# A change to a kernel

A Trainium2 kernel in raw Bass. Each change is traced through the code before it is run; then its result is given, and at the end why.

## The inputs

From the reference program:

~~~python
kernel_name = 'mk_hybrid_d1_jaxref_r8_0cd0e3'
~~~

The reference program's inputs, by name, type and shape:

~~~text
L0_attn_a_x: float32 [4, 512, 128]
L0_attn_a_proj_w: float32 [2, 128, 512]
L0_attn_a_proj_b: float32 [2, 512]
L0_attn_a_reto_w: float32 [2, 128, 128]
L0_attn_a_reto_b: float32 [2, 128]
L0_attn_a_ln1_g: float32 [2, 128]
L0_attn_a_ln1_b: float32 [2, 128]
L0_attn_a_ln2_g: float32 [2, 128]
L0_attn_a_ln2_b: float32 [2, 128]
L0_attn_a_ffn1_w: float32 [2, 128, 512]
L0_attn_a_ffn1_b: float32 [2, 512]
L0_attn_a_ffn2_w: float32 [2, 512, 128]
L0_attn_a_ffn2_b: float32 [2, 128]
L0_attn_a_lnf_g: float32 [128]
L0_attn_a_lnf_b: float32 [128]
L0_attn_b_Wq: float32 [16, 128, 8]
L0_attn_b_Wk: float32 [16, 128, 8]
L0_attn_b_Wv: float32 [16, 128, 8]
L0_attn_b_Wo: float32 [128, 128]
L0_attn_b_bo: float32 [128]
L0_ffn_gate_w: float32 [128, 8]
L0_ffn_w1: float32 [8, 128, 512]
L0_ffn_w3: float32 [8, 128, 512]
L0_ffn_w2: float32 [8, 512, 128]
~~~

## The kernel

This version passes the check below. Parts that the changes do not touch are left out, as marked.

~~~python
from contextlib import ExitStack
import numpy as np
import concourse.bass as bass
from concourse import mybir
ALU = mybir.AluOpType
ACT = mybir.ActivationFunctionType
F32 = mybir.dt.float32
F32R = mybir.dt.float32r
BF16 = mybir.dt.bfloat16
I32 = mybir.dt.int32
AX_X = mybir.AxisListType.X
P = 128
D = 128
NT = 16
SEQ = 4
TPS = NT // SEQ
L = TPS * P
LAYERS = 2
# ... lines 19 to 39 left out
C_ONES = C_G128 + 1
# ... lines 41 to 60 left out
LN0, LNF, LNM1, LNC, LNM2 = 0, 2 * LAYERS + 1, 2 * LAYERS + 2, 2 * LAYERS + 3, 2 * LAYERS + 4
TURNED = [n for n in range(9) if n not in (LN0, LNF)]
# ... lines 63 to 83 left out
    for layer in range(LAYERS):
# ... lines 85 to 124 left out
def mixer_kernel(nc, a_x, a_const, a_decay, a_proj_w, a_proj_bc, a_kv_b, a_reto_w, a_reto_b, a_lng, a_lnb,
                 a_lnf, a_ffn1_w, a_ffn1_b, a_ffn2_w, a_ffn2_b, a_wqkv, a_wo, a_bo,
                 a_gate_w, a_w1, a_w3, a_w2, a_out):
    with ExitStack() as ctx:
# ... lines 129 to 132 left out
        def sem(name):
            return ctx.enter_context(nc.semaphore(name))
# ... lines 135 to 143 left out
        lnf = sb("lnf", [P, 2, D])
# ... lines 145 to 148 left out
        ffn2_b = sb("ffn2_b", [1, LAYERS, D])
# ... lines 150 to 158 left out
        X = sb("X", [P, NT, D])
        R = sb("R", [P, NT, D])
        xn = sb("xn", [P, NT, D])
# ... lines 162 to 181 left out
        qkt_att = R[:, 0:2 * TPS, :].rearrange("p (a i) n -> p a (i n)", a=2)
# ... lines 183 to 218 left out
        PB = ps("PB", [P, 2, 512])
        PC = ps("PC", [P, 2, 512])
# ... lines 221 to 224 left out
        ones_row = const[0:1, C_ONES:C_ONES + P]
# ... lines 226 to 229 left out
        in_ffn = sem("in_ffn")
# ... lines 231 to 233 left out
        out_done = sem("out_done")
        filled = sem("filled")
        stack_fill = sem("stack_fill")
        parts_out = sem("parts_out")
        st_in = (sem("st_ina"), sem("st_inb"))
        max_out = sem("max_out")
        max_in = sem("max_in")
        v_chain = sem("v_chain")
        p_chain = sem("p_chain")
        xn_ready = sem("xn_ready")
        stats_sb = sem("stats_sb")
        nrm_sb = sem("nrm_sb")
        xn_act = sem("xn_act")
        ring_ps = sem("ring_ps")
        ring_sb = sem("ring_sb")
        pair_ps = sem("pair_ps")
        pair_sb = (sem("pair_sba"), sem("pair_sbb"))
        xl_ready = sem("xl_ready")
        qt_sb = sem("qt_sb")
        q2_sb = sem("q2_sb")
        q3_sb = sem("q3_sb")
        qg_sb = sem("qg_sb")
        kv_ps = sem("kv_ps")
        kv_sb = sem("kv_sb")
        vp_sb = sem("vp_sb")
        kg_sb = sem("kg_sb")
        sc_ps = sem("sc_ps")
        pm_sb = sem("pm_sb")
        re_ps = sem("re_ps")
        rg_sb = sem("rg_sb")
        state_sb = sem("state_sb")
        ro_ps = sem("ro_ps")
        ro_up = sem("ro_up")
        f1_ps = sem("f1_ps")
# ... lines 268 to 273 stand in the diff
        lg_e = sem("lg_e")
        w_hi = sem("w_hi")
        w_lo = sem("w_lo")
        m1a_ps = sem("m1a_ps")
        m1_ps = sem("m1_ps")
        m1_si = sem("m1_si")
        m1_sb = sem("m1_sb")
        m2_ps = sem("m2_ps")
        m2_up = sem("m2_up")
        att_const = sem("att_const")
        va_sb = sem("va_sb")
        mx_sb = sem("mx_sb")
        ex_ps = sem("ex_ps")
        ex_sb = sem("ex_sb")
        av_ps = sem("av_ps")
        ao_raw = sem("ao_raw")
        in_ret_n, in_ffn_n, in_att_n = 5 * 16, 10 * 16, 2 * 16
        block = ctx.enter_context(nc.Block())
        A = LAYERS * SEQ
        def wait_ring(eng, *key):
            eng.wait_ge(ring_sb, RING[key] + 1)
        def wait_pair(eng, *key):
            eng.wait_ge(pair_sb[PAIR[key] % 2], PAIR[key] // 2 + 1)
        def wait_front(eng, what, c):
            if c >= A + 2:
                wait_pair(eng, what, c - A)
            else:
                wait_ring(eng, *front_key(what, c))
        @block.sync
        def _(sp):
            x_t = a_x.rearrange("(t p) d -> p t d", p=P)
            for s in range(SEQ):
                sp.dma_start(X[:, TPS * s:TPS * s + TPS, :], x_t[:, TPS * s:TPS * s + TPS, :]).then_inc(in_x[s], 16)
                if s == 0:
# ... lines 308 to 314 left out
            for b in range(2):
                for stack, fill in ((qst, zeros), (kst, ones)):
                    sp.dma_start(stack[KQ:KS, b, :].rearrange("r (h n) -> r h n", h=H),
                                 fill.unsqueeze(1).to_broadcast([KS - KQ, H, L])).then_inc(stack_fill, 16)
            sp.dma_start(decay[:, :, :], a_decay.rearrange("p (h n) -> p h n", h=H)).then_inc(in_decay, 16)
            sp.dma_start(reto_w[:, :, :], a_reto_w.rearrange("l d n -> d l n")).then_inc(in_ffn, 16)
            sp.dma_start(reto_b[:, :, :], a_reto_b.rearrange("(a l) n -> a l n", a=1)).then_inc(in_ffn, 16)
            sp.dma_start(lnf[:, :, :], a_lnf.partition_broadcast(P)).then_inc(in_ffn, 16)
            sp.dma_start(ffn1_w, a_ffn1_w.rearrange("l d n -> d l n")).then_inc(in_ffn, 16)
            sp.dma_start(ffn1_b[:, :, :], a_ffn1_b.rearrange("p (l f) -> p l f", l=LAYERS)).then_inc(in_ffn, 16)
            for layer in range(LAYERS):
                sp.dma_start(ffn2_w[:, layer, :, :],
                             a_ffn2_w[layer].rearrange("(f p) n -> p f n", p=P)).then_inc(in_ffn, 16)
            sp.dma_start(ffn2_b[:, :, :], a_ffn2_b.rearrange("(a l) n -> a l n", a=1)).then_inc(in_ffn, 16)
            sp.dma_start(gate_w[:, :], a_gate_w).then_inc(in_ffn, 16)
            sp.dma_start(bo[:, :], a_bo.rearrange("(a n) -> a n", a=1)).then_inc(in_ffn, 16)
            def stacks(c):
# ... lines 332 to 340 left out
                if 2 <= c < LAYERS * SEQ + 2:
                    sp.wait_ge(sc_ps, 2 * TPS * (c - 1))
                if c >= LAYERS * SEQ + 2:
                    sp.wait_ge(ex_ps, NV * (c - 1 - LAYERS * SEQ))
                for u in range(NP3):
                    r = slice(NP3 * HD * u, NP3 * HD * (u + 1))
                    q = parts_dram[b, 0:NP3, 0].rearrange("i (k h) n -> i k (h n)", h=H)
                    k = parts_dram[b, u:u + NP3, 1].rearrange("i (k h) n -> i k (h n)", h=H)
                    sp.dma_start(qst[r, b, :], q).then_inc(st_in[b], 16)
                    sp.dma_start(kst[r, b, :], k).then_inc(st_in[b], 16)
                sp.dma_start(qst[KQ:KQ + NP3, b, :], qst[KQ + 8:KQ + 8 + NP3, b, :]).then_inc(st_in[b], 16)
            def expert_w13(m, e):
                n = m * E + e
                if n >= 2:
                    sp.wait_ge(w_lo, n - 1)
                    sp.wait_ge(w_hi, n - 1)
                sp.dma_start(w13[n % 2][:, 0, :], a_w1[e]).then_inc(in_w13[n % 2], 16)
                sp.dma_start(w13[n % 2][:, 1, :], a_w3[e]).then_inc(in_w13[n % 2], 16)
            def expert_w2(m, e):
                n = m * E + e
                if n >= 2:
                    sp.wait_ge(m2_ps, SEQ * (n - 1))
                sp.dma_start(w2[n % 2], a_w2[e].rearrange("(f p) d -> p f d", p=P)).then_inc(in_w2[n % 2], 16)
            def maxima(g):
                b = (g // NG) % 2
                o = (g % NG) * HG * L
                wait_pair(sp, "mx", g)
                if g >= 1:
                    sp.wait_ge(max_in, 16 * g)
                sp.dma_start(max_dram, mxT).then_inc(max_out, 16)
                sp.wait_ge(max_out, 16 * (g + 1))
                sp.dma_start(qst[KQ:KQ + NP3, b, o:o + HG * L], max_dram.rearrange("(i h) n -> i (h n)", h=HG)
                             ).then_inc(max_in, 16)
# ... lines 374 to 384 stand in the diff
            sp.dma_start(wqkv, a_wqkv.rearrange("c d n -> d c n")).then_inc(in_att, 16)
            sp.dma_start(wo, a_wo).then_inc(in_att, 16)
            for e in range(2, E):
                expert_w13(0, e)
                expert_w2(0, e)
            expert_w13(1, 0)
            expert_w13(1, 1)
            stacks(A)
            stacks(A + 1)
            expert_w2(1, 0)
            expert_w2(1, 1)
            for g in range(NG * SEQ):
                maxima(g)
                if g % NG == 0 and 1 <= g // NG < SEQ - 1:
                    stacks(A + g // NG + 1)
            for e in range(2, E):
                expert_w13(1, e)
                expert_w2(1, e)
            o_t = a_out.rearrange("(t p) d -> p t d", p=P)
            for s in range(SEQ):
                sp.wait_ge(m2_up, 2 * SEQ * E - SEQ + s + 1)
                sp.dma_start(o_t[:, TPS * s:TPS * s + TPS, :], X[:, TPS * s:TPS * s + TPS, :]).then_inc(out_done, 16)
            sp.wait_ge(out_done, 16 * SEQ)
        @block.gpsimd
        def _(pool):
            nc.gpsimd.memset(pm[0:KS - KQ, 0:2, 0:L // 2], 0.0).then_inc(filled, 1)
            pool.wait_ge(filled, 1)
            nc.gpsimd.memset(ones[0:NP3, :], 1.0).then_inc(filled, 1)
            pool.wait_ge(filled, 2)
            nc.gpsimd.memset(vp, 0.0)
            def first_rest(c):
                wait_front(pool, "k", c)
                nc.gpsimd.tensor_tensor(qkt_ret if c < A else qkt_att, qkf[:, :, :], qkp[:, 0, :, :],
                                        ALU.subtract).then_inc(qt_sb, 1)
            def second_rest(c):
                pool.wait_ge(q2_sb, c + 1)
                nc.gpsimd.tensor_tensor(qkp[:, 2, :, :], qkt_ret if c < A else qkt_att, qkp[:, 1, :, :],
                                        ALU.subtract).then_inc(q3_sb, 1)
            def part_rests(c):
                first_rest(c)
                second_rest(c)
            def link(ins):
                p_chain_n[0] += 1
                ins.then_inc(p_chain, 1)
                pool.wait_ge(p_chain, p_chain_n[0])
            p_chain_n = [0]
            def norm_factors(b):
                pool.wait_ge(stats_sb, b + 1)
                if b >= 1:
                    pool.wait_ge(xn_act, b)
                v, y, z, w = (nrm[:, k, :] for k in range(4))
                link(nc.gpsimd.tensor_scalar(v, mvr[:, b % 2, :, 1], EPS, None, ALU.add))
                link(nc.gpsimd.tensor_scalar(y.bitcast(I32), v.bitcast(I32), -0.5, float(0x5f3759df),
                                             ALU.mult, ALU.add))
                for _ in range(3):
                    link(nc.gpsimd.tensor_tensor(z, y, y, ALU.mult))
                    link(nc.gpsimd.tensor_tensor(z, z, v, ALU.mult))
                    link(nc.gpsimd.tensor_scalar(z, z, -0.5, 1.5, ALU.mult, ALU.add))
                    link(nc.gpsimd.tensor_tensor(y, y, z, ALU.mult))
                link(nc.gpsimd.tensor_tensor(w, y, mvr[:, b % 2, :, 0], ALU.mult))
                nc.gpsimd.tensor_scalar(w, w, -1.0, None, ALU.mult).then_inc(nrm_sb, 1)
            def decay_k(g):
                pool.wait_ge(kv_sb, g + 1)
                if g >= 2:
                    pool.wait_ge(re_ps, g - 1)
                nc.gpsimd.tensor_copy(
                    vp[:, g % 2, :, :].rearrange("p a (g r) -> p a g r", g=HG)[:, :, :, 0:HD],
# ... lines 452 to 457 stand in the diff
                wait_ring(pool, "turn", (LNM1, LNM2)[m], s)
                nc.gpsimd.tensor_tensor(xl[:, s * L:(s + 1) * L], xT[:, t % 2, :],
                                        xh[:, s * L:(s + 1) * L].bitcast(F32), ALU.subtract).then_inc(xl_ready, 1)
            def low_weights(n):
                pool.wait_ge(in_w13[n % 2], 32 * (n // 2 + 1))
                pool.wait_ge(w_hi, n + 1)
                if n >= 2:
                    pool.wait_ge(m1_ps, SEQ * FB * (n - 1))
                nc.gpsimd.tensor_tensor(w13l[:, n % 2, :, :], w13[n % 2],
                                        w13h[:, n % 2, :, :].bitcast(F32), ALU.subtract).then_inc(w_lo, 1)
            pool.wait_ge(in_const, 16)
            part_rests(0)
            for layer in range(LAYERS):
                for s in range(SEQ):
                    if s + 1 < SEQ:
                        first_rest(layer * SEQ + s + 1)
                    decay_k(layer * NT + s * TPS)
                    if s + 1 < SEQ:
                        second_rest(layer * SEQ + s + 1)
                    decay_k(layer * NT + s * TPS + 1)
                    if s >= 1:
                        norm_factors(layer * SEQ + s - 1)
                    for k in range(2, TPS):
                        decay_k(layer * NT + s * TPS + k)
# ... lines 482 to 487 stand in the diff
            nc.gpsimd.memset(va[:, :, :, :], 0.0).then_inc(va_zero, 1)
            pool.wait_ge(va_zero, 1)
            for j in range(TPS):
# ... lines 491 to 499 stand in the diff
                    part_rests(A)
                    part_rests(A + 1)
                    for s in range(2, SEQ):
                        part_rests(A + s)
        @block.vector
        def _(dve):
            chain = [0]
            def link(ins):
                chain[0] += 1
                ins.then_inc(v_chain, 1)
                dve.wait_ge(v_chain, chain[0])
            def bc(ap, shape, axis):
                return ap.unsqueeze(axis).to_broadcast(shape)
            def norm(n, s, src, out, count=1):
                tiles = count * TPS
                for k in range(tiles):
                    ins = nc.vector.bn_stats(st6[:, k, :], src[:, TPS * s + k, :])
                link(ins)
                for k in range(tiles):
                    ins = nc.vector.bn_aggr(mv[:, k, :], st6[:, k, :])
                link(ins)
                v, y, z = (rs[:, i, 0:tiles] for i in range(3))
                link(nc.vector.tensor_scalar(v, mv[:, 0:tiles, 1], EPS, None, ALU.add))
                link(nc.vector.tensor_scalar(y.bitcast(I32), v.bitcast(I32), -0.5, float(0x5f3759df),
                                             ALU.mult, ALU.add))
                for _ in range(3):
                    link(nc.vector.tensor_tensor(z, y, y, ALU.mult))
                    link(nc.vector.scalar_tensor_tensor(out=z, in0=z, scalar=-0.5, in1=v, op0=ALU.mult,
                                                        op1=ALU.mult))
                    link(nc.vector.scalar_tensor_tensor(out=y, in0=z, scalar=1.5, in1=y, op0=ALU.add,
                                                        op1=ALU.mult))
                for k in range(tiles):
                    t = TPS * s + k
                    ins = nc.vector.tensor_scalar(out[:, t, :], src[:, t, :], mv[:, k, 0:1], y[:, k:k + 1],
# ... lines 534 to 539 stand in the diff
                def keys_values(t):
                    g = layer * NT + t
                    dve.wait_ge(kv_ps, g + 1)
                    if g >= 2:
                        dve.wait_ge(re_ps, g - 1)
                        dve.wait_ge(kg_sb, g - 1)
                        dve.wait_ge(vp_sb, g - 1)
                    nc.vector.tensor_tensor(kvb[:, g % 2, :], PC[:, 0, 0:2 * D], kv_b[:, layer, :],
                                            ALU.add).then_inc(kv_sb, 1)
                def decay_q(s):
                    c = layer * SEQ + s
                    wait_front(dve, "q", c)
                    if c >= 2:
                        dve.wait_ge(re_ps, TPS * (c - 1))
                    nc.vector.tensor_tensor(
                        qgT[:, c % 2, :].rearrange("p (t n) -> p t n", t=TPS),
                        qkf[:, 0, :].rearrange("p (t n) -> p t n", t=TPS),
                        bc(const[:, C_GQ:C_GQ + P], [P, TPS, P], 1), ALU.mult).then_inc(qg_sb, 1)
                def decay_scores(t, u):
                    g = layer * NT + t
                    dve.wait_ge(sc_ps, 2 * g + u + 1)
                    src = PA if u == 0 else PB
                    nc.vector.tensor_tensor(pm[:, 2 * (g % 2) + u, :],
                                            src[:, :, :].rearrange("p b n -> p (b n)"),
                                            decay[:, 8 * u:8 * u + 8, :].rearrange("p h n -> p (h n)"),
                                            ALU.mult).then_inc(pm_sb, 1)
                def gate(t):
                    g = layer * NT + t
                    c = g // TPS
                    dve.wait_ge(re_ps, g + 1)
                    wait_ring(dve, "xo", layer, t // TPS)
                    if g >= 2:
                        dve.wait_ge(ro_ps, g - 1)
                    nc.vector.tensor_tensor(rgT[:, g % 2, :], PC[:, 1, 0:P],
                                            sxT[:, c % 2, (t % TPS) * P:(t % TPS + 1) * P],
                                            ALU.mult).then_inc(rg_sb, 1)
                    if t % TPS < TPS - 1:
                        link(nc.vector.tensor_tensor(dst[:, :], PC[:, 1, P:2 * P], const[:, C_BLK:C_BLK + P],
                                                     ALU.mult))
                        if t % TPS == 0:
                            ins = nc.vector.tensor_copy(state[:, g % 2, :], dst[:, :])
                        else:
                            ins = nc.vector.scalar_tensor_tensor(
                                out=state[:, g % 2, :], in0=state[:, (g - 1) % 2, :],
                                scalar=const[:, C_G128:C_G128 + 1], in1=dst[:, :], op0=ALU.mult, op1=ALU.add)
                        ins.then_inc(state_sb, 1)
                        dve.wait_ge(state_sb, c * (TPS - 1) + t % TPS + 1)
                def add_out(t):
                    g = layer * NT + t
                    dve.wait_ge(ro_ps, g + 1)
                    nc.vector.tensor_tensor(R[:, t, :], PC[:, 1, 0:D], R[:, t, :], ALU.add).then_inc(ro_up, 1)
                    dve.wait_ge(ro_up, g + 1)
                    ins = nc.vector.bn_stats(str_[:, t % TPS, :], R[:, t, :])
                    if t % TPS == TPS - 1:
                        link(ins)
                        c = g // TPS
                        if c >= 2:
                            dve.wait_ge(nrm_sb, c - 1)
                        for k in range(TPS):
                            ins = nc.vector.bn_aggr(mvr[:, c % 2, k, :], str_[:, k, :])
                        ins.then_inc(stats_sb, 1)
                decay_q(0)
                if layer == 0:
                    dve.wait_ge(in_x[2], 16)
                    dve.wait_ge(in_x[3], 16)
                    norm(LN0, 2, X, R, 2)
                    norm(1, 2, R, xn, 2)
                    dve.wait_ge(in_decay, 16)
                    dve.wait_ge(in_ffn, in_ffn_n)
                    dve.wait_ge(stack_fill, 4 * 16)
                for t in range(NT + 2):
                    if t < NT:
                        keys_values(t)
                        if t % TPS == 2 and t // TPS + 1 < SEQ:
                            decay_q(t // TPS + 1)
                        decay_scores(t, 0)
                    if t >= 2:
                        add_out(t - 2)
                    if t < NT:
                        decay_scores(t, 1)
# ... lines 620 to 642 stand in the diff
                wait_ring(dve, "router", m, s)
                link(nc.vector.tensor_reduce(lgm[:, :], lg[:, :, :], AX_X, ALU.max))
                nc.vector.tensor_tensor(lgd[:, :, :], lg[:, :, :], bc(lgm[:, :], [P, TPS, E], 2),
                                        ALU.subtract).then_inc(lg_d, 1)
                for k in range(TPS):
                    for o, op in ((cgt, ALU.is_gt), (cge, ALU.is_ge)):
                        ins = nc.vector.tensor_tensor(o[:, k, :, :], bc(lg[:, k, :], [P, E, E], 1),
                                                      bc(lg[:, k, :], [P, E, E], 2), op)
                link(ins)
                flat = cge.rearrange("p k a b -> p k (a b)")
                link(nc.vector.tensor_tensor(flat, flat, bc(const[:, C_TRI:C_TRI + E * E], [P, TPS, E * E], 1),
                                             ALU.mult))
                link(nc.vector.tensor_tensor(cgt, cgt, cge, ALU.max))
                nc.vector.tensor_reduce(rank[:, :, :], cgt, AX_X, ALU.add).then_inc(routed, 1)
                dve.wait_ge(routed, c + 1)
                dve.wait_ge(lg_e, c + 1)
                w = wi[:, TPS * s:TPS * s + TPS, :]
                link(nc.vector.scalar_tensor_tensor(out=w, in0=rank[:, :, :], scalar=2.0, in1=lge[:, :, :],
                                                    op0=ALU.is_lt, op1=ALU.mult))
                link(nc.vector.tensor_reduce(wsum[:, :], w, AX_X, ALU.add))
                link(nc.vector.reciprocal(wsum[:, :], wsum[:, :]))
                link(nc.vector.tensor_tensor(w, w, bc(wsum[:, :], [P, TPS, E], 2), ALU.mult))
            def round_weights(n):
                dve.wait_ge(in_w13[n % 2], 32 * (n // 2 + 1))
                if n >= 2:
                    dve.wait_ge(m1_ps, SEQ * FB * (n - 1))
                    dve.wait_ge(w_lo, n - 1)
                nc.vector.tensor_copy(w13h[:, n % 2, :, :], w13[n % 2]).then_inc(w_hi, 1)
            def experts(m):
                def add_expert(e, s):
                    b = (m * E + e) * SEQ + s
                    dve.wait_ge(m2_ps, b + 1)
                    if e >= 1:
                        dve.wait_ge(m2_up, b - SEQ + 1)
                    for k in range(TPS):
                        t = TPS * s + k
                        ins = nc.vector.scalar_tensor_tensor(
                            out=X[:, t, :], in0=PC[:, b % 2, k * D:(k + 1) * D], scalar=wi[:, t, e:e + 1],
                            in1=X[:, t, :], op0=ALU.mult, op1=ALU.add)
                    ins.then_inc(m2_up, 1)
                    if e == E - 1 and m == 0:
                        dve.wait_ge(m2_up, b + 1)
                        norm(LNC, s, X, xn)
                route(m, 0)
                prev = None
                for e in range(E):
                    for s in range(SEQ):
                        b = (m * E + e) * SEQ + s
                        for f in range(FB):
# ... lines 692 to 696 left out
                            nc.vector.tensor_tensor(hT[:, b % 2, f, :], silu_a[:, g % 2, :],
                                                    PB[:, g % 2, :], ALU.mult).then_inc(m1_sb, 1)
# ... lines 699 to 706 left out
            def attention():
# ... lines 708 to 724 left out
                def minus_max(g):
# ... lines 726 to 729 left out
                    link(nc.vector.tensor_scalar(mxb[:, :, 0, :], rmax[:, :, :], -1.0, None, ALU.mult))
                    link(nc.vector.scalar_tensor_tensor(out=mxr[:, :, :], in0=rmax[:, :, :], scalar=-1.0,
                                                        in1=mxb[:, :, 0, :], op0=ALU.mult, op1=ALU.subtract))
                    link(nc.vector.tensor_copy(mxb[:, :, 1, :], mxr[:, :, :]))
                    link(nc.vector.tensor_tensor(mxb[:, :, 2, :], mxr[:, :, :], mxb[:, :, 1, :], ALU.subtract))
# ... lines 735 to 737 left out
                def weigh(s, b):
# ... lines 739 to 741 left out
                    link(nc.vector.reciprocal(rden[:, b, :, :, :], o[:, :, :, HG * HD:HG * HD + HG]))
                    for c in range(2):
                        a = 2 * b + c
                        ins = nc.vector.tensor_tensor(
                            xn[:, TPS * s:TPS * s + TPS, HG * HD * a:HG * HD * (a + 1)].rearrange(
                                "p i (g k) -> p i g k", g=HG),
                            PA[:, n % 2, :].rearrange("p (i c g k) -> p i c g k", i=TPS, c=2, k=HD)[:, :, c, 0:HG, :],
                            bc(rden[:, b, :, c, :], [P, TPS, HG, HD], 3), ALU.mult)
                    ins.then_inc(pair_sb[n % 2], 1)
                def add_out(s):
                    n = PAIR[("wo", s)]
                    dve.wait_ge(pair_ps, n + 1)
                    r = slice(TPS * s, TPS * s + TPS)
                    nc.vector.tensor_tensor(X[:, r, :], PA[:, n % 2, :].rearrange("p (i n) -> p i n", i=TPS),
                                            X[:, r, :], ALU.add).then_inc(pair_sb[n % 2], 1)
                    wait_pair(dve, "wo", s)
                    norm(LNM2, s, X, xn)
# ... lines 759 to 780 left out
            for s in range(2):
                dve.wait_ge(in_x[s], 16)
                norm(LN0, s, X, R)
                norm(1, s, R, xn)
# ... lines 785 to 798 left out
        def _(act):
# ... lines 800 to 840 left out
                turn(n, s, ring("turn", n, s)).then_inc(ring_sb, 1)
            def logits(m, s):
                c = m * SEQ + s
                plain_turn((LNM1, LNM2)[m], s)
                src = ring("router", m, s)
                if c >= 1:
                    act.wait_ge(routed, c)
                nc.scalar.activation(lg[:, :, :].rearrange("p k e -> p (k e)"), src[:, 0:TPS * E],
                                     ACT.Copy).then_inc(ring_sb, 1)
            def exp_logits(m, s):
                act.wait_ge(lg_d, m * SEQ + s + 1)
                nc.scalar.activation(lge[:, :, :], lgd[:, :, :], ACT.Exp).then_inc(lg_e, 1)
            def normalize(layer, s):
                act.wait_ge(nrm_sb, layer * SEQ + s + 1)
                for k in range(TPS):
                    t = TPS * s + k
                    ins = nc.scalar.activation(xn[:, t, :], R[:, t, :], ACT.Identity, bias=nrm[:, 3, k:k + 1],
                                               scale=nrm[:, 1, k:k + 1])
                ins.then_inc(xn_act, 1)
            def retention(layer):
                for s in range(SEQ):
                    c = layer * SEQ + s
                    if s + 1 < SEQ:
                        front(c + 1)
                    else:
                        plain_turn(2 + 2 * layer, 0)
                    nc.scalar.activation(sxT[:, c % 2, :], ring("xo", layer, s), ACT.Silu,
                                         bias=proj_bc[:, layer, 3:4]).then_inc(ring_sb, 1)
                    if s >= 1:
                        normalize(layer, s - 1)
            def feed_forward(layer):
                for s in range(SEQ):
                    b = layer * SEQ + s
# ... lines 874 to 880 stand in the diff
                    if s == 0:
                        normalize(layer, SEQ - 1)
                    if s + 1 < SEQ:
                        plain_turn(2 + 2 * layer, s + 1)
                    elif layer + 1 < LAYERS:
                        front((layer + 1) * SEQ)
                    else:
                        logits(0, 0)
            def experts(m):
                exp_logits(m, 0)
                for e in range(E):
                    for s in range(SEQ):
                        for f in range(FB):
                            g = ((m * E + e) * SEQ + s) * FB + f
                            act.wait_ge(m1a_ps, g + 1)
                            if g >= 2:
                                act.wait_ge(m1_sb, g - 1)
                            nc.scalar.activation(silu_a[:, g % 2, :], PA[:, g % 2, :], ACT.Silu).then_inc(m1_si, 1)
                            if e == 0 and s + 1 < SEQ and f == 1:
                                logits(m, s + 1)
                        if e == 0 and s + 1 < SEQ:
                            exp_logits(m, s + 1)
                if m == 0:
                    front(A)
                    front(A + 1)
            def attention():
                def run(uses):
                    for use in uses:
                        what, s = use[:2]
                        if what in ("max", "tr", "wo"):
                            continue
                        n = PAIR[use]
                        act.wait_ge(pair_ps, n + 1)
# ... lines 914 to 936 left out
                def exps(s, v):
# ... lines 938 to 943 left out
                    nc.scalar.activation(pt[:, u % 4, :, 0:w], (PB, PC)[u % 2][:, :, 0:w], ACT.Exp,
# ... lines 945 to 967 left out
        def _(pe):
            mm = nc.tensor.matmul
# ... lines 970 to 979 left out
            def turns(n, s, bank):
# ... lines 981 to 984 left out
                for k in range(TPS):
                    ins = nc.tensor.transpose(bank[:, k * P:(k + 1) * P], xn[:, TPS * s + k, :], ident)
# ... lines 987 to 989 left out
            def channels(c, what, bank):
# ... lines 991 to 993 left out
                return mm(bank, w, xT[:, turn_no(*front_key("turn", c)[1:]) % 2, :], start=True, stop=True)
            def token_values(s, bank):
                wait_front(pe, "turn", A + s)
                x = xT[:, turn_no(LNC, s) % 2, :]
                for k in range(TPS):
                    ins = mm(bank[:, k * P:(k + 1) * P], x[:, k * P:(k + 1) * P], wqkv[:, 2, :], start=True,
# ... lines 1000 to 1008 left out
            def route(m, s):
                n = (LNM1, LNM2)[m]
                plain_turn(n, s)
                bank = ring("router", m, s)
                wait_ring(pe, "turn", n, s)
                for k in range(TPS):
                    ins = mm(bank[:, k * E:(k + 1) * E], xT[:, turn_no(n, s) % 2, k * P:(k + 1) * P], gate_w[:, :],
                             start=True, stop=True)
                ins.then_inc(ring_ps, 1)
            def retention(layer):
# ... lines 1019 to 1021 left out
                def gate_input(s):
                    x = xT[:, turn_no(1 + 2 * layer, s) % 2, :]
                    mm(ring("xo", layer, s), proj_w[:, layer, 3 * D:4 * D], x, start=True,
                       stop=True).then_inc(ring_ps, 1)
                def keys_values(t):
# ... lines 1027 to 1029 left out
                    mm(PC[:, 0, 0:2 * D], tile_x(t), proj_w[:, layer, D:3 * D], start=True,
                       stop=True).then_inc(kv_ps, 1)
                def scores(t, u):
# ... lines 1033 to 1037 left out
                    for h in range(8 * u, 8 * u + 8):
                        k = h % 8
                        o = h * L + (t % TPS) * P
                        ins = mm((PA, PB)[u][:, k // 4, (k % 4) * P:(k % 4 + 1) * P], kst[:, c, o:o + P],
                                 qst[:, c, o:o + P], start=True, stop=True)
                    ins.then_inc(sc_ps, 1)
                def retain(t):
# ... lines 1045 to 1056 left out
                    if not first:
                        pe.wait_ge(qg_sb, g // TPS + 1)
                        mm(PC[:, 1, 0:P], state[:, (g - 1) % 2, :],
                           qgT[:, (g // TPS) % 2, (t % TPS) * P:(t % TPS + 1) * P], start=True, stop=False,
                           skip_group_check=True)
                    for h in range(H):
                        a, k = divmod(h, HG)
                        ins = mm(PC[32 * a:32 * a + 32, 1, 0:P], vp[:, g % 2, a, 32 * k:32 * k + 32],
                                 pm[:, 2 * (g % 2) + h // 8, (h % 8) * P:(h % 8 + 1) * P],
                                 start=first and k == 0, stop=k == HG - 1, skip_group_check=True)
                    if t % TPS < TPS - 1:
                        ins = mm(PC[:, 1, P:2 * P], kg[:, g % 2, :], kvb[:, g % 2, D:2 * D], start=True, stop=True,
                                 skip_group_check=True)
                    ins.then_inc(re_ps, 1)
                def project_out(t):
# ... lines 1072 to 1077 left out
                        pe.wait_ge(ro_up, g)
                    mm(PC[:, 1, 0:D], rgT[:, g % 2, :], reto_w[:, layer, :], start=True, stop=False)
                    mm(PC[:, 1, 0:D], ones_row, reto_b[:, layer, :], start=False, stop=True).then_inc(ro_ps, 1)
                def ahead(s):
                    if s + 1 < SEQ:
                        front(layer * SEQ + s + 1)
                    else:
                        plain_turn(2 + 2 * layer, 0)
                ahead(0)
                for t in range(NT + 2):
                    if t < NT:
                        if t % TPS == 0:
                            gate_input(t // TPS)
                        keys_values(t)
                        scores(t, 0)
                    if t >= 2:
                        project_out(t - 2)
                    if t < NT:
                        scores(t, 1)
                    if 1 <= t < NT + 1:
                        retain(t - 1)
                    if t % TPS == TPS - 1 and t + 1 < NT:
                        ahead(t // TPS + 1)
            def feed_forward(layer):
                def up(s):
                    wait_ring(pe, "turn", 2 + 2 * layer, s)
                    x = xT[:, turn_no(2 + 2 * layer, s) % 2, :]
                    for f in range(FB):
                        g = (layer * SEQ + s) * FB + f
                        if g >= 4:
                            pe.wait_ge(f1_sb, g - 3)
                        mm((PA, PB)[f // 2][:, f % 2, :], ffn1_w[:, layer, f * P:(f + 1) * P], x, start=True,
                           stop=True).then_inc(f1_ps, 1)
# ... lines 1111 to 1125 stand in the diff
                for s in range(SEQ):
                    if s + 1 < SEQ:
                        plain_turn(2 + 2 * layer, s + 1)
                        up(s + 1)
                    elif layer + 1 < LAYERS:
                        front((layer + 1) * SEQ)
                    down(s)
# ... lines 1133 to 1139 stand in the diff
                    b = n * SEQ + s
                    pe.wait_ge(in_w2[n % 2], 16 * (n // 2 + 1))
                    pe.wait_ge(m1_sb, (b + 1) * FB)
                    if b >= 2:
                        pe.wait_ge(m2_up, b - 1)
                    for k in range(TPS):
                        for f in range(FB):
                            ins = mm(PC[:, b % 2, k * D:(k + 1) * D], hT[:, b % 2, f, k * P:(k + 1) * P],
                                     w2[n % 2][:, f, :], start=f == 0, stop=f == FB - 1)
                    ins.then_inc(m2_ps, 1)
                prev = None
                for e in range(E):
                    n = m * E + e
                    pe.wait_ge(w_hi, n + 1)
                    pe.wait_ge(w_lo, n + 1)
                    for s in range(SEQ):
                        if e == 0:
                            wait_ring(pe, "turn", (LNM1, LNM2)[m], s)
                            pe.wait_ge(xl_ready, m * SEQ + s + 1)
                        x = slice(s * L, (s + 1) * L)
                        for f in range(FB):
                            g = (n * SEQ + s) * FB + f
                            c = slice(f * P, (f + 1) * P)
                            for k, (bank, read, done) in enumerate(((PA, m1_si, m1a_ps), (PB, m1_sb, m1_ps))):
                                if g >= 2:
                                    pe.wait_ge(read, g - 1)
                                mm(bank[:, g % 2, :], w13h[:, n % 2, k, c], xh[:, x], start=True, stop=False)
                                mm(bank[:, g % 2, :], w13h[:, n % 2, k, c], xl[:, x], start=False, stop=False)
                                ins = mm(bank[:, g % 2, :], w13l[:, n % 2, k, c], xh[:, x], start=False, stop=True)
                                ins.then_inc(done, 1)
                            if e == 0 and s + 1 < SEQ and f == 1:
                                route(m, s + 1)
                            if f == 1 and prev is not None:
# ... lines 1173 to 1182 left out
            def attention():
                def head(h, c, o, n):
                    return slice(h * L + o, h * L + o + n)
                def max_scores(g, n):
                    i, h = max_unit(g, n)
                    s = g // NG
                    bank = pair("max", g, n)
                    pe.wait_ge(st_in[s % 2], 7 * 16 * ((A + s) // 2 + 1))
                    w = (i + 1) * P
                    mm(bank[:, i * P:w], idb[:, :], mqb[:, :], start=True, stop=False, skip_group_check=True)
                    o = h * L
                    mm(bank[:, 0:w], qst[:, s % 2, o + i * P:o + w], kst[:, s % 2, o:o + w],
                       start=False, stop=True, skip_group_check=True).then_inc(pair_ps, 1)
                def turn_max(g):
                    bank = pair("mx", g)
                    pe.wait_ge(mx_sb, g + 1)
                    for i in range(TPS):
                        ins = nc.tensor.transpose(bank[0:NP3 * HG, i * P:(i + 1) * P], mxf[:, i, :], ident)
                    ins.then_inc(pair_ps, 1)
                def exp_scores(s, v):
# ... lines 1203 to 1209 left out
                    bank = (PB, PC)[u % 2]
                    for k in range(2):
                        mm(bank[:, k, 0:P], idb[:, :], mkb[:, :], start=True, stop=False, skip_group_check=True)
                    for k in range(2):
                        o = (2 * p + k) * L + j * P
                        ins = mm(bank[:, k, 0:w], kst[:, s % 2, o:o + P], qst[:, s % 2, o:o + w],
                                 start=False, stop=True, skip_group_check=True)
                    ins.then_inc(ex_ps, 1)
                def weighted(u):
# ... lines 1219 to 1226 left out
                    for k in range(2):
# ... lines 1228 to 1230 left out
                        ins = mm((P6, P7)[a // 2][r:r + 64, j * P:L], va[:, j, a, 64 * g:64 * g + 64],
# ... lines 1232 to 1234 left out
                def turn_weighted(s, b):
                    bank = pair("tr", s, b)
                    pe.wait_ge(ao_raw, 2 * s + b + 1)
                    for i in range(TPS):
                        ins = nc.tensor.transpose(bank[:, i * P:(i + 1) * P], aor[:, b, i * P:(i + 1) * P], ident)
                    ins.then_inc(pair_ps, 1)
                def turn_out(s):
                    bank = pair("ao", s)
                    wait_pair(pe, "tr", s, 0)
                    wait_pair(pe, "tr", s, 1)
                    for i in range(TPS):
                        ins = nc.tensor.transpose(bank[:, i * P:(i + 1) * P], xn[:, TPS * s + i, :], ident)
                    ins.then_inc(pair_ps, 1)
                def project(s):
                    bank = pair("wo", s)
                    wait_pair(pe, "ao", s)
                    for i in range(TPS):
                        o = bank[:, i * D:(i + 1) * D]
                        mm(o, aoT[:, i * P:(i + 1) * P], wo, start=True, stop=False)
                        ins = mm(o, ones_row, bo[:, :], start=False, stop=True)
# ... lines 1255 to 1292 left out
            pe.wait_ge(in_ffn, in_ffn_n)
# ... lines 1294 to 1301 left out
def kernel(**inputs):
# ... lines 1303 to 1314 left out
    arrays = {
# ... lines 1316 to 1325 left out
        "lnf": np.stack([a["L0_attn_a_lnf_g"], a["L0_attn_a_lnf_b"]]),
# ... lines 1327 to 1329 left out
        "ffn2_b": a["L0_attn_a_ffn2_b"],
# ... lines 1331 to 1348 left out
~~~

## The check

Each version is built for the chip and then run in the instruction-level simulator with its race detector on. The run must end, and the outputs must be finite and agree with the reference within bounds. A version can fail by a data race, a semaphore race, a deadlock, NaN or inf, wrong values, a read of memory that it has not written, or a refusal by the build. The simulator fills memory that was never written with NaN and refuses most reads of bytes that still belong to an earlier tile. The race detector takes semaphore waits and drains, with what follows from them, as order. Queue order serves between TensorE's matmuls and transposes, except in the row-tile case below; on another engine it does not order a compute instruction's write after an earlier compute instruction's read, whatever the distance. It also counts as data races, when nothing orders them, two engines on one PSUM bank and 32-partition quadrant, reads included; two matmuls from different row tiles of one tiling mode into one bank and quadrant; and two Pool instructions in which different Q7 cores both read or both write the same 16 partitions, the cores being counted from each operand's start partition. A wait on an engine's compute instruction covers its earlier compute instructions. Most reads of SBUF or PSUM bytes last written under another tensor's name are refused, padding included.

## Change 1, to the kernel above

~~~diff
--- before.py
+++ after.py
@@ -268,6 +268,8 @@
         f1_sb = sem("f1_sb")
         f2_ps = sem("f2_ps")
         f2_up = sem("f2_up")
+        lnf_sb = sem("lnf_sb")
+        left_sb = sem("left_sb")
         lg_d = sem("lg_d")
         routed = sem("routed")
         va_zero = sem("va_zero")
@@ -374,11 +376,11 @@
             for c in range(LAYERS * SEQ):
                 stacks(c)
                 if c == SEQ:
-                    sp.wait_ge(f2_ps, NT)
+                    sp.wait_ge(f2_ps, SEQ)
                     expert_w13(0, 0)
             sp.wait_ge(kv_ps, LAYERS * NT)
             expert_w13(0, 1)
-            sp.wait_ge(f2_ps, LAYERS * NT)
+            sp.wait_ge(f2_ps, LAYERS * SEQ)
             expert_w2(0, 0)
             sp.wait_ge(kv_sb, LAYERS * NT)
             expert_w2(0, 1)
@@ -452,6 +454,13 @@
                     kvb[:, g % 2, D:2 * D].rearrange("p (a g k) -> p a g k", a=NG, g=HG)).then_inc(vp_sb, 1)
                 nc.gpsimd.tensor_tensor(kg[:, g % 2, :], kvb[:, g % 2, 0:D], const[:, C_GK:C_GK + P],
                                         ALU.mult).then_inc(kg_sb, 1)
+            def leave_blocks(s):
+                pool.wait_ge(lnf_sb, s + 1)
+                r = slice(TPS * s, TPS * s + TPS)
+                gain, shift = (lnf[:, k, :].unsqueeze(1).to_broadcast([P, TPS, D]) for k in range(2))
+                link(nc.gpsimd.tensor_tensor(xn[:, r, :], xn[:, r, :], gain, ALU.mult))
+                link(nc.gpsimd.tensor_tensor(xn[:, r, :], xn[:, r, :], shift, ALU.add))
+                nc.gpsimd.tensor_tensor(X[:, r, :], X[:, r, :], xn[:, r, :], ALU.add).then_inc(left_sb, 1)
             def low_input(m, s):
                 k = m * SEQ + s
                 t = turn_no((LNM1, LNM2)[m], s)
@@ -482,6 +491,7 @@
                 norm_factors(layer * SEQ + SEQ - 1)
                 if layer + 1 < LAYERS:
                     part_rests((layer + 1) * SEQ)
+            pool.wait_ge(in_ffn, in_ffn_n)
             low_weights(0)
             pool.wait_ge(rg_sb, LAYERS * NT)
             pool.wait_ge(re_ps, LAYERS * NT)
@@ -491,9 +501,14 @@
                 ins = nc.gpsimd.memset(
                     va[:, j, :, 0:HG * 65].rearrange("p a (g r) -> p a g r", g=HG)[:, :, :, HG * HD], 1.0)
             ins.then_inc(va_zero, 1)
+            for s in range(SEQ - 2):
+                leave_blocks(s)
             for m in range(2):
                 for s in range(SEQ):
                     low_input(m, s)
+                    if m == 0 and s == 0:
+                        leave_blocks(SEQ - 2)
+                        leave_blocks(SEQ - 1)
                 for n in range(m * E + 1, min((m + 1) * E + 1, 2 * E)):
                     low_weights(n)
                 if m == 0:
@@ -534,6 +549,8 @@
                                                   ALU.subtract, ALU.mult)
                 if n in TURNED:
                     ins.then_inc(xn_ready, count)
+                elif n == LNF:
+                    ins.then_inc(lnf_sb, 1)
                 else:
                     link(ins)
             def retention(layer):
@@ -620,23 +637,23 @@
                     if 1 <= t < NT + 1:
                         gate(t - 1)
             def feed_forward(layer):
-                for t in range(NT):
-                    g = layer * NT + t
-                    dve.wait_ge(f2_ps, g + 1)
-                    nc.vector.tensor_tensor(R[:, t, :], PC[:, g % 2, 0:D], R[:, t, :], ALU.add).then_inc(f2_up, 1)
-                    if t % TPS == TPS - 1:
-                        s = t // TPS
-                        dve.wait_ge(f2_up, g + 1)
-                        if layer + 1 < LAYERS:
-                            norm(3 + 2 * layer, s, R, xn)
-                        else:
-                            leave_blocks(s)
-            def leave_blocks(s):
-                norm(LNF, s, R, xn)
-                r = slice(TPS * s, TPS * s + TPS)
-                link(nc.vector.tensor_tensor(xn[:, r, :], xn[:, r, :], bc(lnf[:, 0, :], [P, TPS, D], 1), ALU.mult))
-                link(nc.vector.tensor_tensor(xn[:, r, :], xn[:, r, :], bc(lnf[:, 1, :], [P, TPS, D], 1), ALU.add))
-                link(nc.vector.tensor_tensor(X[:, r, :], X[:, r, :], xn[:, r, :], ALU.add))
+                for s in range(SEQ):
+                    b = layer * SEQ + s
+                    r = slice(TPS * s, TPS * s + TPS)
+                    dve.wait_ge(f2_ps, b + 1)
+                    nc.vector.tensor_tensor(R[:, r, :], PC[:, b % 2, :].rearrange("p (k n) -> p k n", k=TPS),
+                                            R[:, r, :], ALU.add).then_inc(f2_up, 1)
+                    dve.wait_ge(f2_up, b + 1)
+                    if layer + 1 < LAYERS:
+                        norm(3 + 2 * layer, s, R, xn)
+                    else:
+                        norm(LNF, s, R, xn)
+                        if s >= 1:
+                            enter_experts(s - 1)
+                if layer + 1 == LAYERS:
+                    enter_experts(SEQ - 1)
+            def enter_experts(s):
+                dve.wait_ge(left_sb, s + 1)
                 norm(LNM1, s, X, xn)
             def route(m, s):
                 c = m * SEQ + s
@@ -874,7 +891,7 @@
                     for f in range(FB):
                         act.wait_ge(f1_ps, b * FB + f + 1)
                         if f == 0 and b >= 2:
-                            act.wait_ge(f2_ps, (b - 1) * TPS)
+                            act.wait_ge(f2_ps, b - 1)
                         src = (PA, PB)[f // 2][:, f % 2, :]
                         nc.scalar.activation(hT[:, b % 2, f, :], src, ACT.Gelu,
                                              bias=ffn1_b[:, layer, f:f + 1]).then_inc(f1_sb, 1)
@@ -1111,15 +1128,15 @@
                 def down(s):
                     b = layer * SEQ + s
                     pe.wait_ge(f1_sb, (b + 1) * FB)
+                    if b >= 2:
+                        pe.wait_ge(f2_up, b - 1)
                     for k in range(TPS):
-                        g = b * TPS + k
-                        if g >= 2:
-                            pe.wait_ge(f2_up, g - 1)
-                        bank = PC[:, g % 2, 0:D]
+                        bank = PC[:, b % 2, k * D:(k + 1) * D]
                         for f in range(FB):
                             mm(bank, hT[:, b % 2, f, k * P:(k + 1) * P], ffn2_w[:, layer, f, :], start=f == 0,
                                stop=False)
-                        mm(bank, ones_row, ffn2_b[:, layer, :], start=False, stop=True).then_inc(f2_ps, 1)
+                        ins = mm(bank, ones_row, ffn2_b[:, layer, :], start=False, stop=True)
+                    ins.then_inc(f2_ps, 1)
                 pe.wait_ge(pm_sb, 2 * NT * (layer + 1))
                 pe.wait_ge(ro_up, NT * (layer + 1))
                 up(0)
@@ -1133,7 +1150,7 @@
                 if layer + 1 == LAYERS:
                     route(0, 0)
                 pe.wait_ge(f1_sb, SEQ * FB * (layer + 1))
-                pe.wait_ge(f2_up, NT * (layer + 1))
+                pe.wait_ge(f2_up, SEQ * (layer + 1))
             def experts(m):
                 def down(e, s):
                     n = m * E + e
~~~

### Trace

1. Hunks in order.
- New semaphores `lnf_sb` and `left_sb`.
- SP: `f2_ps` thresholds go from NT and 2·NT (16, 32) to SEQ and 2·SEQ (4, 8).
- Pool: new `leave_blocks(s)` on `xn`, `lnf`, `X`; a wait on `in_ffn`; calls for s=0,1 before the `low_input` loop and for s=2,3 after `low_input(0, 0)`.
- DVE `norm`: n == LNF increments `lnf_sb` instead of linking.
- DVE `feed_forward`: one add per block of four tiles from `PC[:, b % 2, :]`; `enter_experts` waits on `left_sb`.
- Act: the `hT` reuse wait becomes `f2_ps >= b-1`.
- PE `down`: four column groups in one bank, one `f2_ps` increment per block, and the `f2_up` wait moved to the head; the tail wait is SEQ·(layer+1).

2. SP counts. Each `down` now gives one increment, so layer 0 ends at 4 and layer 1 at 8. `sp.wait_ge(f2_ps, SEQ)` and `LAYERS * SEQ` name the same events as 16 and 32 did. Printed uses of `f2_ps` and `f2_up` in Act, PE and DVE are all converted. Some lines of those engines are left out; a use there cannot be checked.

3. Does PE overwrite a PC bank that DVE still reads? For b=0,1 there is no `f2_up` wait, but PE has waited `ro_up >= NT*(layer+1)`, the last retention read of PC on DVE, and that wait covers the earlier `keys_values` and `gate` reads too. For b=2, `f2_up >= 1` means block 0 has left bank 0. For b=4,5 the values needed, 3 and 4, were reached at the end of layer 0, and `ro_up >= 32` covers layer 1's retention. For b=7, `f2_up >= 6` means b=5 was read, which is bank 1. Closed by `pe.wait_ge(f2_up, b - 1)`.

4. Four groups in a bank. The bank is 512 fp32, and k·128 to (k+1)·128 fills it exactly. Does start=True on group k=1 spoil group 0? By the Trainium skill's PSUM page, `first_mm` clears bits over the bank and not data; group 0 has already had its stop=True bias matmul, so nothing accumulates there again. The K=1 bias matmul between K=128 ones has the same sequence in `project`, and each group already placed it in the bank of its K=128 partners. `ins` is the last group's bias matmul; TensorE matmuls complete in program order, so `f2_ps` covers all four.

5. After `experts` starts, `down(e, s)` writes PC from b=0. The tail wait `f2_up >= 8` precedes it. Between layers, `f2_up >= 4` precedes retention's PC writes. Both banks are free.

6. Act `hT[:, b % 2]`: b=2 needs `f2_ps >= 1`, so `down(0)` has finished reading `hT[:, 0]`. At b=7, 6 means down(5) is done. Correct.

7. DVE add: `R[:, r, :]` is [128, 4, 128] and the PC view is [128, 4, 128], with one PSUM input. `dve.wait_ge(f2_up, b + 1)` comes before `norm` reads R. The wait `f2_ps >= b+1` puts it after `down(s)`, hence after `up(s)` and the transposes of that block's `xn`, so writing `xn` there does not meet a PE read.

8. The link after norm(LNF) is gone. Could the next `norm` overwrite `mv` or `rs` while the last `tensor_scalar` reads them? Run s=1: norm(LNF,1) ends with `lnf_sb`=2; enter_experts(0) waits `left_sb >= 1`, which says nothing about `lnf_sb`=2. The next writes go to `st6`, whose earlier reader `bn_aggr` was linked. Then `link(ins)` waits for that `bn_stats`, and a wait on a compute instruction covers its engine's earlier compute instructions, so the old `tensor_scalar` reads are finished before `bn_aggr` writes `mv`. For s=0, the `f2_up` wait of s=1 does the same.

9. Pool data. `lnf` arrives by DMA; ten DMAs raise `in_ffn` (reto_w, reto_b, lnf, ffn1_w, ffn1_b, two ffn2_w, ffn2_b, gate_w, bo), 160 in all, equal to `in_ffn_n`. `xn` for block s is complete on `lnf_sb >= s+1`. X came from DMA, and DVE waited for `in_x` before its earlier instructions, so `lnf_sb` carries that order and also closes DVE's earlier reads of X. The two in-place operations are linked on `p_chain`. The third raises `left_sb`, and DVE waits for it before reading X and rewriting `xn`.

10. Operands for GpSimd: all in SBUF, dim 0 the partitions, all starting alike, so each Q7 core stays in its own 16. The broadcast [128, 1, 128] to [128, 4, 128] is a zero step in a free dim. Legal.

11. `xn_ready` order: LNF is not in TURNED. LNM1 increments still come in order s=0..3 with nothing TURNED between, so PE's indexing by turn is unchanged.

12. Cycle search. DVE at s=1 needs `left_sb` 1: Pool leave_blocks(0) needs `lnf_sb` 1, already given. At s=2, the same with 2. At s=3 DVE gives `lnf_sb` 4, then needs `left_sb` 3, that is leave_blocks(2), behind `low_input(0, 0)`. That waits for the turn of LNM1 block 0. PE issues it in `route(0, 0)` after down(3); down(3) needs `f2_up` 6, given at s=1, and `xn_ready` for LNM1 block 0 is also given at s=1. Act reaches `logits(0, 0)` after its last gelu and needs no later DVE work. So Pool passes `low_input(0, 0)`, does leave_blocks(2), then (3) with `lnf_sb` 4 already there. DVE then passes enter_experts(2) and (3). No cycle here.

13. Ahead of leave_blocks(0) Pool sits in `low_weights(0)`, which waits `w_hi >= 1`, raised by `round_weights(0)` on DVE. If that call came after `feed_forward(1)`, DVE and Pool would block each other. The call is on lines left out. What is printed: `expert_w13(0, 0)` is issued as soon as layer 0's feed-forward ends, and Pool's `rg_sb` and `re_ps` waits follow `low_weights(0)`; they would be redundant if `w_hi` came only after the whole feed-forward. That speaks for an early call. It remains unproven.

14. `qkt_att` views R[0:8], which Pool writes in `part_rests(A)`. That comes after leave_blocks(3) in Pool's queue, and `lnf_sb` 4 ends every norm(LNF) read of R. Closed.

15. Weighing: nothing printed gives a race, a wrong count or an illegal operand. The riskiest new access is Pool's in-place work on `xn` and X between two DVE norms, closed by `pool.wait_ge(lnf_sb, s + 1)` and `dve.wait_ge(left_sb, s + 1)`. The leftover risk is a deadlock through the unseen place of `round_weights(0)`. The forecast is a pass.

Verdict before the run: it passes the check (chance of passing: 80 in 100).

### Result

The version passed the check.

## Why change 1 passed

A near version deadlocked:

~~~text
DeadlockException: Deadlock detected!
simulate(): machine quiescent with 64 timeline(s) still parked — deadlock:
  core 0 I-195: parked on SemWait { wait: SyncWait { sync_type: semaphore, id: 164, ant_name: Some("m2_ps"), wait_mode: sem_ge_imm, wait_value: Some(4), wait_reg: None }, receive_overhead_ns: 0 }
  core 0 I-2353: parked on SemWait { wait: SyncWait { sync_type: semaphore, id: 153, ant_name: Some("left_sb"), wait_mode: sem_ge_imm, wait_value: Some(4), wait_reg: None }, receive_overhead_ns: 7 }
[cut]
~~~

From that version to this one:

~~~diff
--- before.py
+++ after.py
@@ -502,10 +502,12 @@
                     va[:, j, :, 0:HG * 65].rearrange("p a (g r) -> p a g r", g=HG)[:, :, :, HG * HD], 1.0)
             ins.then_inc(va_zero, 1)
-            leave_blocks(0)
+            for s in range(SEQ - 2):
+                leave_blocks(s)
             for m in range(2):
                 for s in range(SEQ):
-                    if m == 0 and s + 1 < SEQ:
-                        leave_blocks(s + 1)
                     low_input(m, s)
+                    if m == 0 and s == 0:
+                        leave_blocks(SEQ - 2)
+                        leave_blocks(SEQ - 1)
                 for n in range(m * E + 1, min((m + 1) * E + 1, 2 * E)):
                     low_weights(n)
~~~

The change makes DVE wait for Pool at each block (`dve.wait_ge(left_sb, s + 1)`), while Pool's `low_input` waits on turns that descend from DVE. It could most easily break in Pool's order. The lines that keep it right are `if m == 0 and s == 0:` with `leave_blocks(SEQ - 2)` and `leave_blocks(SEQ - 1)`: of the `low_input` calls, only `low_input(0, 0)` stands before them. Its turn comes from PE's `route(0, 0)` and Act's `logits(0, 0)`, both at the end of `feed_forward`, and `norm(LNM1, 0, ...)` already runs on DVE in trip s=1.

The near version put `leave_blocks(3)` behind `low_input(0, 1)`. That turn is made by `logits(m, s + 1)` inside Act's `experts`, behind `exp_logits(0, 0)`, which waits for `lg_d`. DVE raises `lg_d` in `route(0, 0)`, called from `experts`, after `enter_experts(3)`, which waits for `left_sb` 4. The circle is closed.

The message shows the `left_sb` wait at 4, the value of `enter_experts(3)`. The `m2_ps` wait at 4 is likely SP's `expert_w2(0, 2)`, SEQ·(2−1) = 4, a bystander. The part of the message shown does not include the Pool and Act waits; they are read from the code, given that one engine's queue stops at its first unmet wait.

On a chip. No chip run of this version is shown, and a pass in the simulator leaves that open.

The trace in hindsight. The forecast was right. Step 12 decided it: it placed `leave_blocks(2)` and `(3)` behind `low_input(0, 0)` alone and found that turn's suppliers ahead of DVE's last wait. It did not ask what one further `low_input` ahead of them would do, and step 15 called the in-place `xn` and X work the riskiest place, whereas the near version failed on Pool's order.

The recounted thresholds hold: 4 and 8 for `f2_ps`, 160 for `in_ffn`, 3 and 4 for b=4 and b=5, 6 for b=7.

Step 13 rested on a left-out call of `round_weights(0)` and a guess at its place; the pass settles that it does not deadlock. Step 2's unseen uses of `f2_ps` and `f2_up` are settled likewise, for this run.

To carry over. When work moves to another engine and the first engine waits for it, list every wait queued ahead of it there, and check that none needs an instruction that the first engine issues only after its own wait.
